# A change to a kernel

A Trainium2 kernel in raw Bass. Each change is traced through the code before it is run; then its result is given, and at the end why.

## The inputs

From the reference program:

~~~python
kernel_name = 'mk_early_fusion_d1_tok_img768_r4_c4f79b'
~~~

The reference program's inputs, by name, type and shape:

~~~text
x: float32 [4, 3, 96, 96]
txt: float32 [4, 512, 192]
L0_tok_curve: int32 [256, 2]
L0_tok_proj_w: float32 [192, 3]
L0_tok_proj_b: float32 [192]
L0_attn_Wq: float32 [192, 768]
L0_attn_Wk: float32 [192, 768]
L0_attn_Wv: float32 [192, 384]
L0_attn_Wg: float32 [192, 384]
L0_attn_Wo: float32 [384, 192]
L0_attn_gn_weight: float32 [384]
L0_attn_gn_bias: float32 [384]
L0_ffn_P: float32 [8, 192, 16]
L0_ffn_C: float32 [8, 64, 16]
L0_ffn_W1: float32 [8, 64, 16, 32]
L0_ffn_b1: float32 [8, 64, 32]
L0_ffn_W2: float32 [8, 64, 32, 16]
L0_ffn_b2: float32 [8, 64, 16]
L0_ffn_G1: float32 [128, 64]
L0_ffn_g1b: float32 [64]
L0_ffn_G2: float32 [64, 192]
L0_ffn_g2b: float32 [192]
~~~

## The kernel

This version passes the check below. Parts that the changes do not touch are left out, as marked.

~~~python
from contextlib import ExitStack
import concourse.bass as bass
from concourse import mybir
F32 = mybir.dt.float32
BF16 = mybir.dt.bfloat16
I32 = mybir.dt.int32
ALU = mybir.AluOpType
ACT = mybir.ActivationFunctionType
AXX = mybir.AxisListType.X
P = 128
B, CIN, IMG = 4, 3, 96
NPATCH, TXT, D = 256, 512, 192
D2 = D - P
T = NPATCH + TXT
CH = T // P
# ... lines 16 to 21 left out
S, R, M, TOPK, HID, GH = 8, 16, 64, 4, 32, 64
BLK = 512
NBLK = B * T // BLK
# ... lines 25 to 29 left out
JBANK, PBANK, TBANK, WBANK, YBANK = 2, 3, 4, 5, 7
# ... lines 31 to 35 left out
def fused_layer(nc, t):
    out = t["out"]
    w1_parts = nc.dram_tensor("w1_parts", (3, P, M * HID), BF16, kind="Internal").ap()
    b1_parts = nc.dram_tensor("b1_parts", (3, P, P), BF16, kind="Internal").ap()
    z_parts = nc.dram_tensor("z_parts", (3, P, B * T), BF16, kind="Internal").ap()
    w_parts = nc.dram_tensor("w_parts", (2, 2, 2, 4, 8, 4, B * T), BF16, kind="Internal").ap()
    w_rows = nc.dram_tensor("w_rows", (2, M, NBLK, 2, BLK), F32, kind="Internal").ap()
    with ExitStack() as ctx:
# ... lines 44 to 49 left out
        h = sb("h", [P, TILES, D])
# ... lines 51 to 59 left out
        zT = sb("zT", [P, B * T])
        cblk = sb("cblk", [P, S * M])
        pw = sb("pw", [P, 2, P])
        wo = sb("wo", [P, VP, D])
# ... lines 64 to 71 left out
        top8 = sb("top8", [P, S, 8])
        norm = sb("norm", [P, 2, 2, S])
# ... lines 74 to 77 left out
        with ExitStack() as region:
            x2 = alloc(region, "x2", [P, 4, D])
            sc = alloc(region, "sc", [P, S, M + 4])
            mr = alloc(region, "mr", [P, S, M + 4])
            wr = alloc(region, "wr", [P, 2, P])
            g2 = alloc(region, "g2", [P, D])
            zr = alloc(region, "zr", [P, BLK])
            zp = alloc(region, "zp", [P, 3, BLK], BF16)
# ... lines 86 to 88 left out
            zp2 = alloc(region, "zp2", [P, 3, BLK], BF16)
            alloc(region, "spare", [P, 120])
            x2T = alloc(region, "x2T", [P, 2, BLK])
            wT_even = alloc(region, "wT_even", [P, 4, BLK])
            dist = alloc(region, "dist", [P, S * M + S * TOPK])
            wn = alloc(region, "wn", [P, S, M])
# ... lines 95 to 100 left out
        with ExitStack() as region:
            ysum = alloc(region, "ysum", [P, 4, BLK])
            dist2 = alloc(region, "dist2", [P, 2, S * M + S * TOPK])
            mr2 = alloc(region, "mr2", [P, 2, S, M + 4])
            wp2 = alloc(region, "wp2", [P, 2, 3, 2, P], BF16)
            zst = alloc(region, "zst", [P, 2, 4, BLK], BF16)
            wst = alloc(region, "wst", [P, 2, 2, BLK], BF16)
            g2b = alloc(region, "g2b", [P, D])
        with ExitStack() as region:
            w1f = alloc(region, "w1f", [P, M * HID])
            w1p = alloc(region, "w1p", [P, 3, M * HID], BF16)
# ... lines 112 to 122 left out
            wblk = alloc(region, "wblk", [B * CIN + 1, B * D])
        gap_b = ctx.enter_context(nc.sbuf_tensor("region_b", [P, 2 * HALF * VP * P], F32))
        with ExitStack() as region:
# ... lines 126 to 141 left out
            xnT = zT[:, 3 * BLK:5 * BLK].rearrange("p (b x n) -> p b x n", b=2, x=4)
            xim = t1q[0:IMG, :, :, :].rearrange("p h a n -> p (h a n)")[:, 0:B * CIN * IMG]
            picked = pT[:, :, :, :].rearrange("p a h d -> p (a h d)")[:, 0:B * CIN * IMG]
        with ExitStack() as region:
            w1st = alloc(region, "w1st", [P, S, M * HID], BF16)
            ring = alloc(region, "ring", [P, RING, BLK])
            wbc = alloc(region, "wbc", [P, 4, 2, BLK])
            wT_odd = alloc(region, "wT_odd", [P, 4, BLK])
# ... lines 150 to 153 left out
            zq = (ring[:, 8:13, :].rearrange("p a n -> p (a n)").bitcast(BF16)[:, 0:9 * BLK]
# ... lines 155 to 157 left out
        ps = ctx.enter_context(nc.psum_tensor("ps", [P, 8 * 512], F32))
        def bank(n, a=0, b=512, p0=0, p1=P):
            return ps[p0:p1, n * 512 + a:n * 512 + b]
        block = ctx.enter_context(nc.Block())
        names = ("zeroed ld_img ld_text ld_row ld_col ld_wblk ld_q ld_k ld_vg ld_rope0 ld_rope1 ld_small ld_osc fill_set ld_mid ld_late ld_ones ld_final ld_bias ld_sel ld_w1 ld_scr0 ld_scr1 st_w1 st_z hot seen picked_s pix_t pixt_s img image "
# ... lines 163 to 166 left out
                 "w_stored r_stored zst_ld wst_ld spread0 spread1 spread2 spread3 w2_lo w2_hi s_full s_copied t_full wT_done "
# ... lines 168 to 211 left out
        def load_w1(eng, a):
            lo = 4 * a
            what = "ld_scr1" if a else "ld_scr0"
            for n, k in enumerate((0, 1, 0, 2, 0, 1)):
                eng.dma_start(w1st[R * n:R * n + R, lo:lo + 4, :],
                              w1_parts[k, 4 * a * R:4 * a * R + 4 * R, :]
                              .rearrange("(s r) n -> r s n", r=R)).then_inc(s[what], 16)
            for k in range(3):
                eng.dma_start(w1st[96 + k:97 + k, lo:lo + 4, :],
                              b1_parts[k, 64 * a:64 * a + 64, :]
                              .rearrange("(o s a) n -> o s (a n)", o=1, s=4)).then_inc(s[what], 16)
        @block.sync
        def _(sp):
# ... lines 225 to 232 left out
            def load_wcat(what, a, b):
                sp.dma_start(wcat[:, 0, a:b], t["wcat"][0:P, a:b]).then_inc(s[what], 16)
                for x in range(2):
                    sp.dma_start(wcat[D2 * x:D2 * x + D2, 1, a:b], t["wcat"][P:D, a:b]).then_inc(s[what], 16)
# ... lines 237 to 242 left out
            load_wcat("ld_k", QK, 2 * QK)
            sp.dma_start(vscale[:, :, :], t["vscale"]).then_inc(s["ld_small"], 16)
            sp.dma_start(causal[:, :], t["causal"]).then_inc(s["ld_small"], 16)
            sp.dma_start(halves[:, :], t["halves"]).then_inc(s["ld_small"], 16)
            load_wcat("ld_vg", 2 * QK, 2 * QK + 2 * HV)
            sp.dma_start(oscale[:, :, :, :], t["oscale"]).then_inc(s["ld_osc"], 16)
            sp.dma_start(rope[:, 2:CH, :, :], t["rope"][:, 2:CH, :, :]).then_inc(s["ld_rope1"], 16)
            sp.dma_start(ropek[:, :, :], t["ropek"]).then_inc(s["ld_rope1"], 16)
            for dst, src in ((gnw[:, :], t["gnw"]), (gnb[:, :], t["gnb"]),
                             (wo[:, :, :], t["wo"].rearrange("(c p) e -> p c e", p=P)),
                             (pw[:, 0, :], t["pw"][0:P, :]), (pw[0:D2, 1, :], t["pw"][P:D, :]),
                             (cblk[:, :], t["cblk"])):
                sp.dma_start(dst, src).then_inc(s["ld_mid"], 16)
            sp.dma_start(w1f[:, :], t["w1"]).then_inc(s["ld_w1"], 16)
            sp.dma_start(b1f[:, :], t["b1"]).then_inc(s["ld_w1"], 16)
            sp.dma_start(w_parts[:, :, :, :, :, 3, :].rearrange("j a t r m n -> (j a t r m) n").bitcast(F32),
                         t["zeros"].to_broadcast([S * M // 2, B * T // 2])).then_inc(s["zeroed"], 16)
            sp.wait_ge(s["w1_lo"], 1)
            for k in range(3):
                sp.dma_start(w1_parts[k], w1p[:, k, :]).then_inc(s["st_w1"], 16)
                sp.dma_start(b1_parts[k], b1p[:, k, :]).then_inc(s["st_w1"], 16)
            def store_z(blk):
                sp.wait_ge(s["z_lo"], blk + 1)
                sp.dma_start(z_parts[:, :, blk * BLK:blk * BLK + BLK].rearrange("k p n -> p k n"),
                             z_parts_of(blk)).then_inc(s["st_z"], 16)
            def store_rows(tile):
                sp.wait_ge(s["wT_done"], tile + 1)
                blk, col = divmod(tile, 4)
                for jj in range(2):
                    sp.dma_start(w_rows[:, :, blk, jj, col * P:col * P + P].rearrange("a m n -> (a m) n"),
                                 gates_of(tile)[:, 2 + jj, :]).then_inc(s["r_stored"], 16)
            def store_gates(tile):
                sp.wait_ge(s["lo_done"], LENT + tile + 1)
                for k in range(3):
                    sp.dma_start(w_parts[:, :, :, :, :, k, tile * P:tile * P + P].rearrange("j a t r m n -> (a t r m) j n"),
                                 wp_of(tile)[:, k, :, :]).then_inc(s["w_stored"], 16)
            def load_z(m):
                blk, a = divmod(m, 2)
                if m >= 2:
                    sp.wait_ge(s["two_full"], 16 * (m - 1))
                if a == 0:
# ... lines 284 to 291 stand in the diff
                if i >= 2:
                    sp.wait_ge(s["duo_w"], 8 * (i - 1))
                v = [w_parts[j, a, kt, :, :, :, blk * BLK:blk * BLK + BLK].rearrange("r m k n -> (r m k) n") for j in range(2)]
                sp.dma_start(wst[:, i % 2, 0, :], v[0]).then_inc(s["wst_ld"], 16)
                sp.dma_start(wst[32:P, i % 2, 1, :], v[1][0:96, :]).then_inc(s["wst_ld"], 16)
                sp.dma_start(wst[0:32, i % 2, 1, :], v[1][96:P, :]).then_inc(s["wst_ld"], 16)
            def load_w2(i, half):
                if i > 0:
                    sp.wait_ge(s["second_done"], 8 * (i - 1) + 4 * half + 4)
                sp.dma_start(w2cur[:, 4 * half:4 * half + 4, :, :].rearrange("p q j r -> p (q j r)"),
                             t["w2"][i % 4, :, 512 * half:512 * half + 512]).then_inc(s["w2_hi" if half else "w2_lo"], 16)
            def spread(g):
                i, n, blk, a, kt = place(g)
                sp.wait_ge(s["r_stored"], 32 * (4 * blk + 4))
                if g >= 4:
                    sp.wait_ge(s["two_done"], g - 3)
                    sp.wait_ge(s["tri_done"], g - 3)
                m = 32 * kt + 4 * n
                sp.dma_start(wbc[:, g % 4, :, :].rearrange("p j n -> p (j n)"),
                             w_rows[a, m:m + 4, blk, :, :].rearrange("m j n -> m (j n)")
                             .rearrange("(o m) n -> o m n", o=1).to_broadcast([HID, 4, 2 * BLK])).then_inc(s[f"spread{g % 4}"], 16)
            def store_out(blk):
                sp.wait_ge(s["fin_h"], 2 * blk + 2)
                for x in range(2):
                    sp.dma_start(out[2 * (blk // 3) + x, (blk % 3) * 2 * P:(blk % 3) * 2 * P + 2 * P, :]
                                 .rearrange("(k p) e -> p k e", p=P),
                                 h[:, blk * 4 + x:blk * 4 + 4:2, :]).then_inc(s["stored"], 16)
            store_rows(0)
            store_gates(0)
            store_rows(1)
            store_gates(1)
            def load_ones(m):
                sp.dma_start(zst[96:99, m, :, :].rearrange("p b n -> p (b n)").bitcast(F32),
                             t["ones"][:, 1024 * m:1024 * m + 1024]).then_inc(s["ld_ones" if m else "ld_late"], 16)
            store_z(0)
            sp.wait_ge(s["st_w1"], 96)
            sp.wait_ge(s["g_full"], PAIRS)
            load_w1(sp, 0)
            store_rows(2)
            sp.wait_ge(s["aq"], TILES)
            sp.wait_ge(s["ak"], TILES)
            attention_over(sp)
            sp.wait_ge(s["wo_s"], PAIRS // 2)
            sp.dma_start(sel[:, :, :].rearrange("p q n -> p (q n)").bitcast(F32), t["sel"]).then_inc(s["ld_sel"], 16)
            store_rows(3)
            store_gates(2)
            store_gates(3)
            sp.dma_start(b2w[:, :, :], t["b2"]).then_inc(s["ld_late"], 16)
            load_w2(0, 0)
            load_w2(0, 1)
            spread(0)
            sp.wait_ge(s["yg_t"], 2)
            load_ones(0)
            sp.wait_ge(s["st_z"], 16)
            load_z(0)
            spread(1)
            sp.wait_ge(s["yg_t"], 4)
            sp.wait_ge(s["zeroed"], 16)
            load_gates(0)
            spread(2)
            spread(3)
            load_ones(1)
            finals = ((g1[:, :], t["g1"]), (g1b[0:GH, 0:1], t["g1b"]), (g1b[GH:P, 0:1], t["g1b"]),
                      (g2[0:GH, :], t["g2"][0:GH, :]), (g2[GH:P, :], t["g2"][0:GH, :]))
            for g in range(GROUPS):
                i, n = divmod(g, 8)
                tile = i + LEAD
                if 0 < g < GROUPS - 3:
                    spread(g + 3)
                if n == 1 and i > 0:
                    load_w2(i, 1)
                if n == 2 and i + 1 < NIT and (i + 1) % 4 != 0:
                    load_gates(i + 1)
                if n == 4 and i + 1 < NIT and (i + 1) % 4 == 0:
                    load_gates(i + 1)
                if n == (3 if i else 6) and i % 2 == 0 and i + 2 < NIT:
                    load_z(i // 2 + 1)
                if n == 5 and i % 4 == 1 and i > 1:
                    store_out(i // 4 - 1)
                if n in (3, 4) and i == 0:
                    store_z(n - 2)
                if n == 7 and i == 0:
                    load_w1(sp, 1)
                if n >= 3 and i == 1:
                    dst, src = finals[n - 3]
                    sp.dma_start(dst, src).then_inc(s["ld_final"], 16)
                if n == 0 and i == 2:
                    sp.dma_start(g2b[:, :], t["g2"][GH:GH + 1, :].to_broadcast([P, D])).then_inc(s["ld_bias"], 16)
                if n == 6 and i in (4, 8, 12):
                    store_z(i // 4 + 2)
                if n == 6 and i + 1 < NIT:
                    load_w2(i + 1, 0)
                if i % 2 == 0 and n == 7 and tile < TILES:
                    store_rows(tile - 1)
                if i % 2 == 1 and tile <= TILES:
                    if n == 0:
                        store_gates(tile - 2)
                    if n == 1:
                        store_rows(tile - 1)
                    if n == 2:
                        store_gates(tile - 1)
            store_out(NBLK - 1)
            sp.wait_ge(s["stored"], 16 * 2 * NBLK)
        @block.tensor
        def _(pe):
            def keep_warm(n, to, cols=512):
                for _ in range(n):
                    pe.matmul(bank(to, 0, cols), vn[:, 0, 0:2, :].rearrange("p e v -> p (e v)"),
                              vn[:, :, :, :].rearrange("p a e v -> p (a e v)")[:, 0:cols], start=True, stop=True)
            pe.wait_ge(s["fill_set"], 1)
            keep_warm(3, 7)
            pe.wait_ge(s["ld_img"], 16)
            pe.wait_ge(s["hot"], 1)
            for n in range(2):
                for k in range(3):
                    mm = pe.matmul(bank(3 * n + k, 0, 384), row_hot[:, n * P:n * P + P],
                                   xim[:, 384 * k:384 * k + 384], start=True, stop=True)
                mm.then_inc(s["seen"], 1)
            def turn_pix(n):
                pe.wait_ge(s["picked_s"], n + 1)
                pe.transpose(bank(6 + n, 0, P, 0, B * CIN + 1), pix[:, n, :], ident[:, :]).then_inc(s["pix_t"], 1)
            def image(n, k):
                pe.wait_ge(s["pixt_s"], n + 1)
                pe.matmul(bank(2 * n + k, 0, 384), pixT[:, n, :], wblk[:, 384 * k:384 * k + 384],
                          start=True, stop=True).then_inc(s["img"], 1)
            keep_warm(2, 7)
# ... lines 418 to 433 left out
            def whole(to, k, x, col, n):
                for a in range(0, n, 512):
                    w = min(512, n - a)
                    pe.matmul(bank(to + a // 512, 0, w), xnT[:, k % 2, x, :], wcat[:, 0, col + a:col + a + w],
                              start=True, stop=False)
            def rest(to, step, k, col, n):
                for a in range(0, n, 512):
                    w = min(512, n - a)
                    for x in range(2):
                        mm = pe.matmul(bank(to + step * x + a // 512, 0, w), xnT[D2 * x:D2 * x + D2, k % 2, 2 + x, :],
# ... lines 444 to 574 left out
                    pe.wait_ge(s["st_out"], sums_before(k))
                if 0 < k < CH:
                    pe.wait_ge(s["flip_s"], 2 * k)
                for g in range(VP):
                    for part in range(2 if k % CH else 1):
                        for e in range(2):
                            o = bank(4 + x, g * P, g * P + P, e * DV, e * DV + DV)
                            if part == 0:
                                mm = pe.matmul(o, vn[:, x, 2 * g + e, :], pT[:, x, 2 * g + e, :], start=True,
                                               stop=(k % CH == 0))
                            else:
                                mm = pe.matmul(o, state[:, 1 if k < CH else k % 2, x, 2 * g + e, :], qT[:, (2 * g + e) // 3, (2 * g + e) % 3 * 2 + x, :],
                                               start=False, stop=True)
                mm.then_inc(s["at_full"], 1)
            def gn_mean(bb, to):
                pe.wait_ge(s["ld_small"], 16 * 3)
                pe.wait_ge(s["gn_in"], bb + 1)
                pe.matmul(bank(to, 0, 12), halves[:, :], gmv[:, 2 * bb:2 * bb + 2, :, :].rearrange("p b g k -> p (b g k)"),
                          start=True, stop=True).then_inc(s["gn_m"], 1)
            def gn_spread(bb, to):
                pe.wait_ge(s["gn_dev"], bb + 1)
                pe.matmul(bank(to, 0, 6), halves[:, :], gtmp[:, 1, :, :].rearrange("p b g -> p (b g)"),
                          start=True, stop=True).then_inc(s["gn_v"], 1)
            def wo_pair(k, to):
                if k >= PAIRS // 2:
                    pe.wait_ge(s["yg_t"], k - PAIRS // 2 + 1)
                elif k % 2:
                    pe.wait_ge(s["yg_o"], k // 2 + 1)
                else:
                    pe.wait_ge(s["yg_e"], k // 2 + 1)
                v = outs(2 * k, 2 * k + 2)
                for x in range(2):
                    for g in range(VP):
                        mm = pe.matmul(bank(to, x * D, x * D + D), v[:, x, g, :], wo[:, g, :], start=(g == 0),
                                       stop=(g == VP - 1))
                mm.then_inc(s["wo_s"], 1)
            def turn_x2(k, to):
                pe.wait_ge(s["x2_d"], k + 1)
                for x in range(2):
                    n = 2 * (k % 2) + x
                    pe.transpose(bank(to, x * P, x * P + P), x2[:, n, 0:P], ident[:, :])
                    mm = pe.transpose(bank(to, 256 + x * P, 256 + x * P + P, 0, D2), x2[:, n, P:D], ident[:, :])
                mm.then_inc(s["x2_t"], 1)
            def project_z(blk, to):
                pe.wait_ge(s["x2_e"], 2 * blk + 2)
# ... lines 620 to 626 stand in the diff
                for g in range(4):
                    mm = pe.transpose(bank(to, g * P, g * P + P),
                                      wn[:, 2 * g:2 * g + 2, :].rearrange("p s m -> p (s m)"), ident[:, :])
                mm.then_inc(s["t_full"], 1)
            xn_turn(0)
            keep_warm(2, 4, 128)
            pe.wait_ge(s["image"], 4)
            pe.wait_ge(s["ld_q"], 16 * 3)
            for k in range(PAIRS):
                p = k - 1
                last = p >= 0
                if last:
                    turn(p, 0)
                if last and p > 0 and flips(p - 1):
                    turn_state(p - 1)
                if k == 11:
                    pe.wait_ge(s["res"], 5)
                    turn_gates(1, 7)
                queries(k, 0)
                queries(k, 1)
                if last:
                    turn(p, 1)
                query_rests(k)
                if k == 7:
                    gn_mean(0, 7)
                if k == 9:
                    turn_x2(0, 7)
                if k == 10:
                    pe.wait_ge(s["res"], 3)
                    scores(1, 7)
                if k == 11:
                    pe.wait_ge(s["wT_done"], 2)
                    scores(2, 7)
                if last:
                    heads(p, 0)
                    heads(p, 1)
                if k == 9:
                    pe.wait_ge(s["x2_e"], 1)
                    turn_x2(1, 7)
                keys(k)
# ... lines 667 to 671 left out
                if k == 9:
                    project_z(0, 7)
# ... lines 674 to 719 left out
            def keep_clock(n, to=7):
                for _ in range(n):
                    pe.matmul(bank(to), ident[:, :], cblk[:, :], start=True, stop=True)
# ... lines 723 to 738 left out
            project_z(1, 7)
# ... lines 740 to 745 left out
            project_z(2, 7)
# ... lines 747 to 749 left out
            scores(LEAD, PBANK)
# ... lines 751 to 761 left out
            def first(g, j):
                i, n, blk, a, kt = place(g)
                to = (0, 1, JBANK, TBANK)[j]
                col = kt * (32 * HID) + n * P
                return pe.matmul(bank(to), w1st[0:99, 4 * a + j, col:col + P], zst[0:99, (i // 2) % 2, j, :],
                                 start=True, stop=True)
            def duo_firsts(g):
                if g % 16 == 0:
                    pe.wait_ge(s["zst_ld"], 96 * (g // 16 + 1))
# ... lines 771 to 813 left out
                                  rows[:, j, :], start=True, stop=False, skip_group_check=True)
                pe.wait_ge(s["duo_done"], g + 1)
                pe.wait_ge(s["two_done"], g + 1)
                pe.wait_ge(s["tri_done"], g + 1)
                for j in range(4):
                    mm = pe.matmul(bank(YBANK, 0, 512, 32 * j, 32 * j + 32), w2cur[:, n, j, :],
                                   ring[:, (4 * g + j) % RING, :],
                                   start=False, stop=(n == 7 and kt == 1 and a == 1), skip_group_check=True)
                mm.then_inc(s["second_done"], 1)
            def first_final(blk, to):
                if blk == 0:
                    pe.wait_ge(s["ld_final"], 16 * 5)
                pe.wait_ge(s["y_kept"], blk + 1)
                for half in range(2):
                    mm = pe.matmul(bank(to, 0, 2 * P, GH * half, GH * half + GH), g1[:, :],
                                   ysum[:, blk % 2, half * 2 * P:half * 2 * P + 2 * P],
                                   start=True, stop=True, skip_group_check=True)
                mm.then_inc(s["u_full"], 1)
            def second_final(blk, half, to):
                pe.wait_ge(s["u_done"], blk + 1)
                if 2 * blk + half > 0:
                    pe.wait_ge(s["fin_h"], 2 * blk + half)
                for n in range(2):
                    mm = pe.matmul(bank(to, n * D, n * D + D), uT[GH * half:GH * half + GH, n * P:n * P + P],
                                   g2[GH * half:GH * half + GH, :], start=True, stop=True)
                mm.then_inc(s["o_full"], 1)
            duo_firsts(0)
            duo_gates(0)
            tri_first(0)
            two_first(0)
            for g in range(GROUPS):
                i, n = divmod(g, 8)
                tile = i + LEAD
                if i in (4, 8, 12):
                    later = i // 4 + 2
                    if n == 0:
                        pe.wait_ge(s["wT_done"], tile - 1)
                        pe.wait_ge(s["s_copied"], tile + 1)
                        turn_x2(2 * later, PBANK)
                    if n == 1:
                        pe.wait_ge(s["x2_e"], 2 * later + 1)
                        turn_x2(2 * later + 1, PBANK)
                    if n == 2:
                        project_z(later, PBANK)
                    if n == 4:
                        pe.wait_ge(s["z_e"], later + 1)
                if n == 4 and tile + 1 < TILES:
                    pe.wait_ge(s["wT_done"], tile if i % 2 else tile - 1)
                    if i > 4:
                        pe.wait_ge(s["fin_h"], 2 * ((i - 1) // 4))
                    if i == 2:
                        keep_clock(1, PBANK)
                    scores(tile + 1, PBANK)
                if g + 1 < GROUPS:
                    duo_firsts(g + 1)
                    tri_first(g + 1)
                if i % 2 == 0 and tile < TILES:
                    if n == 5:
                        pe.wait_ge(s["s_copied"], min(TILES, tile + 2))
                        turn_gates(tile - 1, PBANK)
                    if n == 7:
                        pe.wait_ge(s["wT_done"], tile)
                        turn_gates(tile, PBANK)
                if g >= 2 and g % 16 != 2:
                    second(g - 2)
                if i % 4 == 1 and i > 1:
                    if n == 0:
                        pe.wait_ge(s["wT_done"], min(TILES, tile))
                        first_final(i // 4 - 1, PBANK)
                    if n == 2:
                        second_final(i // 4 - 1, 0, PBANK)
                    if n == 3:
                        second_final(i // 4 - 1, 1, PBANK)
                if g + 1 < GROUPS:
                    duo_gates(g + 1)
                    two_first(g + 1)
                if g % 16 == 2:
                    second(g - 2)
            second(GROUPS - 2)
            second(GROUPS - 1)
            first_final(NBLK - 1, PBANK)
            pe.wait_ge(s["duo_done"], GROUPS)
            second_final(NBLK - 1, 0, WBANK)
            second_final(NBLK - 1, 1, WBANK + 1)
        @block.scalar
        def _(act):
            act.wait_ge(s["fill_set"], 1)
            act.activation(act_carrier[:, :], act_carrier[:, :], ACT.Sqrt)
            def pix_out(n):
                act.wait_ge(s["pix_t"], n + 1)
                act.copy(pixT[:, n, :], bank(6 + n, 0, P, 0, B * CIN + 1)).then_inc(s["pixt_s"], 1)
            def image_out(m, n, k):
                act.wait_ge(s["img"], m)
                act.copy(h[:, 12 * k + 2 * n:12 * k + 2 * n + 2, :],
                         bank(2 * n + k, 0, 384).rearrange("p (b e) -> p b e", b=2)).then_inc(s["image"], 1)
            pix_out(0)
            image_out(1, 0, 0)
            pix_out(1)
            image_out(2, 1, 0)
            def ln_root(n, a, b):
                act.wait_ge(s["ln_var"], n)
                act.activation(lns[:, 3, a:b], lns[:, 2, a:b], ACT.Sqrt).then_inc(s["ln_std"], 1)
            ln_root(1, 0, 2)
            image_out(3, 0, 1)
            image_out(4, 1, 1)
            def xn_out(k):
                act.wait_ge(s["xn_t"], k + 1)
                if k > 1:
                    act.wait_ge(s["g_full"], k - 1)
                act.copy(xnT[:, k % 2, :, :], bank(7).rearrange("p (x n) -> p x n", x=4)).then_inc(s["xn_e"], 1)
            def keep(k, x):
                if not plain(k):
                    return
                act.wait_ge(s["turned"], turns_before(k) + x + 1)
                if k > 0:
                    act.wait_ge(s["at_full"], 2 * (k - 1) + x + 1)
                col = 4 * 512 + x * QK
                act.copy(kT[:, x, :, :].rearrange("p h n -> p (h n)"), ps[:, col:col + QK]).then_inc(s["kept"], 1)
            def keep_state(k, x):
# ... lines 933 to 982 left out
            def z_out(blk, at):
                act.wait_ge(s["z_s"], blk + 1)
                act.copy(zT[:, blk * BLK:blk * BLK + BLK], bank(at)).then_inc(s["z_e"], 1)
            def z_high(blk):
# ... lines 987 to 991 left out
                act.copy(z_parts_of(blk)[:, 0, :], zT[:, blk * BLK:blk * BLK + BLK]).then_inc(s["z_hi"], 1)
# ... lines 993 to 995 left out
            def copy_scores(tile, at):
# ... lines 997 to 999 left out
                act.copy(sc[:, :, 0:M], bank(at).rearrange("p (s m) -> p s m", m=M)).then_inc(s["s_copied"], 1)
# ... lines 1001 to 1099 left out
            z_out(2, 7)
            z_high(1)
            z_high(2)
            act.activation(act_carrier[:, :], ident[:, 0:1], ACT.Gelu_apprx_tanh)
            z_mid(1)
            copy_scores(LEAD, PBANK)
            z_mid(2)
            def keep_y(blk):
                act.wait_ge(s["second_done"], 32 * blk + 32)
                if blk >= 2:
                    act.wait_ge(s["u_full"], blk - 1)
                act.copy(ysum[:, blk % 2, :], bank(YBANK)).then_inc(s["y_kept"], 1)
            def final_gelu(blk, at):
                act.wait_ge(s["u_full"], blk + 1)
                if blk == 0:
                    act.wait_ge(s["ld_final"], 16 * 5)
                if blk > 0:
                    act.wait_ge(s["o_full"], 2 * blk)
                act.activation(uT, bank(at, 0, 2 * P), ACT.Gelu_apprx_tanh,
                               bias=g1b[:, 0:1]).then_inc(s["u_done"], 1)
            for g in range(GROUPS):
                i, n = divmod(g, 8)
                slot = (4 * g) % RING
                tile = i + LEAD
                act.wait_ge(s["duo_full"], g + 1)
                act.activation(ring[:, slot:slot + 2, :].rearrange("p a n -> p (a n)"), ps[:, 0:2 * BLK],
                               ACT.Gelu_apprx_tanh).then_inc(s["duo_gelu"], 1)
                if i % 2 == 0 and n == 6 and tile < TILES:
                    keep_gates(tile - 1, PBANK)
                if i % 2 == 1 and n == 0 and tile <= TILES:
                    keep_gates(tile - 1, PBANK)
                if i % 4 == 0 and i > 0 and n == 2:
                    keep_y(i // 4 - 1)
                act.wait_ge(s["tri_full"], g + 1)
                act.activation(ring[:, slot + 3, :], bank(TBANK), ACT.Gelu_apprx_tanh).then_inc(s["tri_gelu"], 1)
                act.wait_ge(s["two_full"], g + 1)
                act.activation(bank(JBANK), bank(JBANK), ACT.Gelu_apprx_tanh).then_inc(s["two_gelu"], 1)
                if i in (4, 8, 12):
                    later = i // 4 + 2
                    if n == 0:
                        x2_out(2 * later, PBANK)
                    if n == 1:
                        x2_out(2 * later + 1, PBANK)
                    if n == 2:
                        z_out(later, PBANK)
                        z_high(later)
                    if n == 4:
                        z_mid(later)
                if n == 1 and i % 4 == 1 and i > 1:
                    final_gelu(i // 4 - 1, PBANK)
                if i % 2 == 0 and n == 3 and tile < TILES:
                    pair_exps(tile)
                if i == 2 and n == 3:
                    ln_root(6, 12, 24)
                if n == 4 and tile + 1 < TILES:
                    copy_scores(tile + 1, PBANK)
            keep_y(NBLK - 1)
            final_gelu(NBLK - 1, PBANK)
        @block.vector
        def _(dve):
            links = [0]
            def link(ins):
                links[0] += 1
                ins.then_inc(s["dchain"], 1)
                dve.wait_ge(s["dchain"], links[0])
            link(dve.memset(pix[:, :, :], 1.0))
            dve.wait_ge(s["ld_row"], 16 * 2)
            dve.tensor_scalar(row_hot[:, :], curve_bc[:, :, 1], iota_p[0:IMG, 0:1], None, ALU.is_equal).then_inc(s["hot"], 1)
            dve.wait_ge(s["ld_col"], 16 * 2)
            link(dve.tensor_copy(curve_f[:, :, :], curve_n[:, :, :]))
            for n in range(2):
                ins = dve.tensor_scalar(col_hot[:, n, :], iota_x[:, :], curve_f[:, n, 0:1], None, ALU.is_equal)
            link(ins)
            for n in range(2):
                dve.wait_ge(s["seen"], n + 1)
                link(dve.tensor_tensor(picked.rearrange("p (k b x) -> p k b x", k=3, x=IMG),
                                       ps[:, 3 * n * 512:(3 * n + 3) * 512].rearrange("p (k f) -> p k f", k=3)[:, :, 0:384]
                                       .rearrange("p k (b x) -> p k b x", x=IMG),
                                       _mid2(col_hot[:, n, :], 3, 4), ALU.mult))
                dve.tensor_reduce(pix[:, n, 0:B * CIN], picked.rearrange("p (n x) -> p n x", x=IMG), AXX,
                                  ALU.add).then_inc(s["picked_s"], 1)
                dve.wait_ge(s["picked_s"], n + 1)
            def tile_stats(tiles):
                for tile in tiles:
                    dve.bn_stats(stats[:, tile, :], h[:, tile, :]).then_inc(s["st1"], 1)
            texts = [tile for tile in range(TILES) if tile % 12 >= 4]
            dve.wait_ge(s["image"], 1)
            tile_stats(range(2))
            def variances(a, b):
# ... lines 1189 to 1195 left out
                link(dve.tensor_scalar(l1, l1, 1.0 / D, EPS, ALU.mult, ALU.add))
# ... lines 1197 to 1207 left out
            def xn_make(k):
                if k > 0:
                    dve.wait_ge(s["xn_t"], k)
                for x in range(2):
# ... lines 1212 to 1214 left out
                    ins = dve.tensor_scalar(xn[:, 2 + x, :].rearrange("p (a d) -> p a d", a=2), _mid(h[:, n, P:D], 2), mean[:, n:n + 1],
# ... lines 1216 to 1358 left out
            def residual(k, at):
                dve.wait_ge(s["wo_s"], k + 1)
                v = h[:, 2 * k:2 * k + 2, :].rearrange("p a e -> p (a e)")
                dve.tensor_tensor(v, bank(at, 0, 2 * D), v, ALU.add).then_inc(s["res"], 1)
# ... lines 1363 to 1366 left out
            def z_rest(blk):
# ... lines 1368 to 1370 left out
                dve.tensor_tensor(zr[:, :], zT[:, blk * BLK:blk * BLK + BLK], z_parts_of(blk)[:, 0, :],
# ... lines 1372 to 1378 left out
            def largest(tile, g0, g1):
# ... lines 1380 to 1383 left out
                for g in range(g0, g1):
                    ins = dve.max(top8[:, g, :], sc[:, g, 0:M])
                if g1 < S:
# ... lines 1387 to 1390 left out
            def mark(tile, g0, g1):
# ... lines 1392 to 1397 left out
                if g1 == S:
                    ins.then_inc(s["t_mr"], 1)
            def normaliser(tile):
                dve.wait_ge(s["e_done"], tile + 1)
                dve.wait_ge(s["p_w"], LENT + before(tile))
                dve.tensor_reduce(norm[:, tile % 2, 0, :], dist_of(tile)[:, S * M:].rearrange("p (s k) -> p s k", k=TOPK), AXX,
# ... lines 1404 to 1406 left out
            def chosen_exps(tile):
                dve.wait_ge(s["t_mr"], LENT + tile + 1)
                dve.wait_ge(s["e_done"], tile + 1)
                dve.scalar_tensor_tensor(mr_of(tile)[:, :, 0:M], mr_of(tile)[:, :, 0:M], TAKEN,
                                         dist_of(tile)[:, 0:S * M].rearrange("p (s m) -> p s m", m=M),
# ... lines 1412 to 1428 left out
            for k in range(PAIRS):
# ... lines 1430 to 1435 left out
                if k == 10:
                    residual(2, 7)
                    mark(0, 0, S)
# ... lines 1439 to 1457 left out
                if k == 10:
                    chosen_exps(0)
                    normaliser(0)
                    largest(1, 0, S)
                if k == 11:
                    largest(2, 0, S)
                    mark(2, 0, S)
# ... lines 1465 to 1479 left out
                if k == 10:
                    residual(3, 7)
                    mark(1, 0, S)
# ... lines 1483 to 1513 left out
                if k == 9:
                    dve.wait_ge(s["wo_s"], 2)
                    dve.memset(sc[:, :, M:M + 4], FILLER)
                    largest(0, 0, S)
# ... lines 1518 to 1521 left out
            largest(3, 0, S)
            mark(3, 0, S)
# ... lines 1524 to 1543 left out
            largest(4, 0, S)
            gate_mul(9)
            mark(4, 0, S)
# ... lines 1547 to 1551 left out
            largest(LEAD, 0, S)
# ... lines 1553 to 1556 left out
            def finish(blk, half, at):
# ... lines 1558 to 1560 left out
                dve.tensor_tensor(v, bank(at, 0, 2 * D), v, ALU.add).then_inc(s["fin_h"], 1)
            for g in range(GROUPS):
# ... lines 1563 to 1577 left out
                if i % 4 == 1 and i > 1 and n in (2, 3):
                    finish(i // 4 - 1, n - 2, PBANK)
# ... lines 1580 to 1589 left out
                if n in (0, 1) and tile < TILES:
                    mark(tile, 3 * n + 3, min(S, 3 * n + 6))
# ... lines 1592 to 1603 left out
        def _(pool):
# ... lines 1605 to 1608 left out
            def rest_of_w1(c):
                a = c * BLK
                pool.tensor_tensor(w1f[:, a:a + BLK], w1f[:, a:a + BLK], w1p[:, 0, a:a + BLK], ALU.subtract)
            def low_of_w1(c):
                a = c * BLK
                pool.tensor_tensor(w1p[:, 2, a:a + BLK], w1f[:, a:a + BLK], w1p[:, 1, a:a + BLK], ALU.subtract)
# ... lines 1615 to 1651 left out
            def z_rest(blk):
# ... lines 1653 to 1655 left out
                pool.tensor_tensor(zr[:, :], zT[:, blk * BLK:blk * BLK + BLK], z_parts_of(blk)[:, 0, :],
# ... lines 1657 to 1660 left out
            def distances(tile):
# ... lines 1662 to 1665 left out
                pool.tensor_tensor(dist_of(tile)[:, 0:S * M].rearrange("p (s m) -> p s m", m=M), sc[:, :, 0:M],
                                   _last(top8[:, :, 0], M), ALU.subtract)
                pool.tensor_tensor(dist_of(tile)[:, S * M:].rearrange("p (s k) -> p s k", k=TOPK), top8[:, :, 0:TOPK],
                                   _last(top8[:, :, 0], TOPK), ALU.subtract).then_inc(s["p_dist"], 1)
            def weights(tile):
# ... lines 1671 to 1674 left out
                pool.tensor_tensor(wn[:, :, :], mr_of(tile)[:, :, 0:M], _last(norm[:, tile % 2, 1, :], M), ALU.mult).then_inc(s["p_w"], 1)
# ... lines 1676 to 1797 left out
def _mid2(v, n, m):
    return v.rearrange("p (o q d) -> p o q d", o=1, q=1).to_broadcast([v.shape[0], n, m, v.shape[1]])
def _last(v, n):
    return v.rearrange("p (d o) -> p d o", o=1).to_broadcast([v.shape[0], v.shape[1], n])
def _bcast(v, n):
    return v.rearrange("(o n) c -> o n c", o=1).to_broadcast([n, v.shape[0], v.shape[1]])
def constants():
    import numpy as np
    pos = np.arange(T, dtype=np.float64)
    half = DQK // 2
    inv = 1.0 / 10000.0 ** (np.arange(half) / half)
    angle = (pos[:, None] * inv[None, :].astype(np.float32)).astype(np.float32).astype(np.float64)
    zeta = (np.arange(half) + half) / DQK
    grow = zeta[None, :] ** (pos[:, None] / 512.0)
    tabs = []
    for decay in (grow, 1.0 / grow):
        c, sn = np.cos(angle) * decay, np.sin(angle) * decay
        tabs += [np.concatenate([c, c], 1), np.concatenate([-sn, sn], 1)]
    rope = np.stack(tabs, 1).reshape(CH, P, 4, P).transpose(1, 0, 2, 3)
    rope[:, :, 0:2, :] = np.stack(tabs[0:2], 1).reshape(CH, P, 2, P).transpose(3, 0, 2, 1)
    ropek = np.stack(tabs[2:4], 1).reshape(CH, P, 2, P)[CH - 1].transpose(2, 1, 0)
    gamma = 1.0 - 2.0 ** (-(5.0 + np.arange(H)))
    row = (1 - gamma[:, None] ** (pos[None, :] + 1)) / (1 - gamma[:, None])
    osc = gamma[:, None] ** pos[None, :] / np.sqrt(row) * DQK ** -0.5
    osc = np.repeat(osc.reshape(VP, 2, 1, T), DV, 2).reshape(VP, P, CH, P).transpose(1, 2, 0, 3)
    vsc = (gamma[None, :] ** -pos[:, None]).reshape(CH, P, H).transpose(1, 0, 2)
    sel = np.zeros((4, 32, 2, 4, HID), np.uint16)
    for m in range(8):
        sel[:, 4 * m:4 * m + 3, m // 4, m % 4, :] = 0x3F80
    halves = np.kron(np.eye(2), np.ones((DV, DV))) / DV
    f = np.float32
    return {"rope": rope.astype(f), "ropek": ropek.astype(f), "oscale": osc.astype(f), "vscale": vsc.astype(f),
            "causal": np.triu(np.ones((P, P))).astype(f), "ident": np.eye(P, dtype=f),
            "sel": sel.reshape(P, 2 * P).view(f), "halves": halves.astype(f),
            "zeros": np.zeros((1, B * T // 2), f), "iota_p": np.arange(P, dtype=f)[:, None], "iota_x": np.tile(np.arange(IMG, dtype=f), (P, 1)),
            "ones": np.full((3, 2048), 0x3F803F80, dtype=np.uint32).view(f)}
def layouts(i):
    import numpy as np
    g = {k: np.asarray(v) for k, v in i.items()}
    f = np.float32
    wblk = np.zeros((B * CIN + 1, B * D), f)
# ... lines 1839 to 1847 stand in the diff
        if k % 4 >= 2:
            v = v.transpose(0, 1, 3, 2, 4)
        lo = R * (k // 4)
        w2[k // 4, :, :, k % 4, :, lo:lo + R] = v.reshape(2, 8, P, R)
    w2 = w2.transpose(0, 1, 4, 2, 3, 5)
    w1 = g["L0_ffn_W1"].transpose(0, 2, 1, 3).copy()
    b1 = g["L0_ffn_b1"].copy()
    for k in (2, 3, 6, 7):
        w1[k] = w1[k].reshape(R, M // 4, 4, HID).transpose(0, 1, 3, 2).reshape(R, M, HID)
        b1[k] = b1[k].reshape(M // 4, 4, HID).transpose(0, 2, 1).reshape(M, HID)
    b2 = np.zeros((2, M, 4, 32), f)
    for k in range(S):
        lo = R * (k // 4)
        b2[k // 4, :, k % 4, lo:lo + R] = g["L0_ffn_b2"][k]
    g1 = g["L0_ffn_G1"].reshape(2, 4, R, GH).transpose(1, 0, 2, 3)
    return {
        "x": g["x"], "txt": g["txt"], "curve": g["L0_tok_curve"], "wblk": wblk,
# ... lines 1865 to 1871 stand in the diff
    }
def kernel(**inputs):
    import concourse.bacc as bacc
    import numpy as np
    from concourse.bass_utils import run_bass_kernel_spmd
    nc = bacc.Bacc("TRN2", target_bir_lowering=False, num_devices=1)
    arrays, aps = {}, {}
    for name, a in {**layouts(inputs), **constants()}.items():
        a = np.ascontiguousarray(a)
        arrays[f"in_{name}"] = a
        aps[name] = nc.dram_tensor(f"in_{name}", a.shape, mybir.dt.from_np(a.dtype), kind="ExternalInput").ap()
    aps["out"] = nc.dram_tensor("out_h", (B, T, D), F32, kind="ExternalOutput").ap()
    fused_layer(nc, aps)
    r = run_bass_kernel_spmd(nc, [arrays], core_ids=[0])
    return r.results[0]["out_h"]
~~~

## The check

Each version is built for the chip and then run in the instruction-level simulator with its race detector on. The run must end, and the outputs must be finite and agree with the reference within bounds. A version can fail by a data race, a semaphore race, a deadlock, NaN or inf, wrong values, a read of memory that it has not written, or a refusal by the build. The simulator fills memory that was never written with NaN and refuses most reads of bytes that still belong to an earlier tile.

## Change 1, to the kernel above

~~~diff
--- before.py
+++ after.py
@@ -284,8 +284,8 @@
                     sp.wait_ge(s["st_z"], 16 * blk + 16)
                 for n, k in enumerate((0, 0, 1, 0, 2, 1)):
                     sp.dma_start(zst[R * n:R * n + R, m % 2, :, :],
-                                 z_parts[k, a * (4 * R):a * (4 * R) + 4 * R, blk * BLK:blk * BLK + BLK]
-                                 .rearrange("(j r) n -> r j n", r=R)).then_inc(s["zst_ld"], 16)
+                                 z_parts[k, :, blk * BLK:blk * BLK + BLK]
+                                 .rearrange("(j a r) n -> a r j n", a=2, r=R)[a]).then_inc(s["zst_ld"], 16)
             def load_gates(i):
                 _, _, blk, a, kt = place(8 * i)
                 sp.wait_ge(s["w_stored"], 48 * min(TILES, 4 * blk + 4))
@@ -620,7 +620,10 @@
                 pe.matmul(bank(to), pw[:, 0, :], x2T[:, 0, :], start=True, stop=False)
                 pe.matmul(bank(to), pw[0:D2, 1, :], x2T[0:D2, 1, :], start=False, stop=True).then_inc(s["z_s"], 1)
             def scores(tile, to):
-                mm = pe.matmul(bank(to), zT[:, tile * P:tile * P + P], cblk[:, :], start=True, stop=True)
+                for j in range(4):
+                    q = 32 * j
+                    mm = pe.matmul(bank(to, j * P, j * P + P), zT[q:q + 32, tile * P:tile * P + P],
+                                   cblk[q:q + 32, j * P:j * P + P], start=True, stop=True)
                 mm.then_inc(s["s_full"], 1)
             def turn_gates(tile, to):
                 pe.wait_ge(s["p_w"], LENT + tile + 1)
@@ -1839,9 +1842,9 @@
     for b in range(B):
         wblk[CIN * b:CIN * b + CIN, D * b:D * b + D] = g["L0_tok_proj_w"].T
         wblk[B * CIN, D * b:D * b + D] = g["L0_tok_proj_b"]
-    cblk = np.zeros((S, R, 4, 2, M), f)
+    cblk = np.zeros((4, 2, R, 4, 2, M), f)
     for k in range(S):
-        cblk[k, :, k % 4, k // 4, :] = g["L0_ffn_C"][k].T
+        cblk[k % 4, k // 4, :, k % 4, k // 4, :] = g["L0_ffn_C"][k].T
     w2 = np.zeros((2, 2, 8, 4, P, 32), f)
     for k in range(S):
         v = g["L0_ffn_W2"][k].reshape(2, 8, 4, HID, R)
@@ -1865,7 +1868,7 @@
         "wcat": np.concatenate([g["L0_attn_Wq"], g["L0_attn_Wk"], g["L0_attn_Wv"], g["L0_attn_Wg"]], 1),
         "wo": g["L0_attn_Wo"], "gnw": g["L0_attn_gn_weight"].reshape(VP, P).T,
         "gnb": g["L0_attn_gn_bias"].reshape(VP, P).T,
-        "pw": g["L0_ffn_P"].transpose(1, 0, 2).reshape(D, S * R), "cblk": cblk.reshape(P, S * M),
+        "pw": g["L0_ffn_P"].reshape(2, 4, D, R).transpose(2, 1, 0, 3).reshape(D, S * R), "cblk": cblk.reshape(P, S * M),
         "w1": w1.reshape(P, M * HID), "b1": b1.reshape(P, P),
         "w2": w2.reshape(4, P, 1024), "b2": b2.reshape(P, 4, 32), "g1": g1.reshape(P, GH),
         "g1b": g["L0_ffn_g1b"].reshape(GH, 1), "g2": np.concatenate([g["L0_ffn_G2"], g["L0_ffn_g2b"][None]], 0),
~~~

### Trace

1. The diff in order.
 - `load_z`: the DRAM source in `z_parts` changes from 64 contiguous rows at `a * 64` to `"(j a r) n -> a r j n"` with index `[a]`. The destination `zst` and `zst_ld` are unchanged.
 - `scores`: one K=128 matmul, N=512, becomes four K=32 matmuls, N=128 each. They read `zT` and `cblk` at partitions 0, 32, 64, 96 and write columns 0, 128, 256, 384 of one bank. `s_full` gets one increment, on the last.
 - `layouts`, `cblk`: rows are reordered from k to (k % 4, k // 4).
 - `layouts`, `pw`: columns are reordered in the same spirit.

2. Does the new row order agree everywhere? `L0_ffn_P` is (S, D, R). `reshape(2, 4, D, R)` indexes a = k // 4, j = k % 4, and `transpose(2, 1, 0, 3)` gives (D, j, a, R). The column is 32j + 16a + r. For k=0 that is 0..15; for k=4, 16..31; for k=5 (j=1, a=1), 48..63; for k=7, 112..127. `project_z` contracts over D, so the rows of `zT` carry exactly this order.

3. `cblk` is (4, 2, 16, 4, 2, 64), with row 32j + 16a + r and column 128j + 64a + m. The integer indices leave a (R, M) view, which is the shape of `C[k].T`. The total is 128 x 512, so `reshape(P, S * M)` holds. For k=5, rows 48..63 carry columns 192..255. The column formula is the old one, so the order of heads in `sc` stays.

4. Can the sliced contraction drop a nonzero product? Columns 128j..128j+127 are nonzero only in rows 32j..32j+31. Slice j=0 covers k=0 and 4; slice j=3 covers k=3 and 7, at rows 96..127 and columns 384..511. The rest of the full product was zero. Mathematically the scores are the same.

5. `load_z` at m=0 gives blk=0, a=0: for j, r the source row is 32j + r, which is k=j. At m=1, a=1: row 32j + 16 + r, which is k=4+j. At m=11, blk=5, a=1: columns 2560..3071 of the same rows. Per DMA the source is [16, 4, 512] and the destination `zst[16n:16n+16, m % 2, :, :]` is [16, 4, 512]. The rearrangement is on the DRAM side, so the partition-step rule for an SBUF operand is not engaged. Is a row read before it is stored? `wait_ge(s["st_z"], 16 * blk + 16)` at a=0 precedes it, and each `store_z` writes all 128 rows of the block in its three parts. For a=1 the same queue has already made that wait. This closes.

6. Does another consumer depend on the old order of `zT` rows? `z_high` and both `z_rest` functions work row by row, as does `store_z`. `keep_clock` reads `cblk` only to occupy the array. `w1st` is loaded by `w1_parts` rows 64a..64a+63, still in order of k, and meets `zst` by (a, j). `first` uses `w1st[0:99, 4 * a + j]` against `zst[..., j, :]`, which is k = 4a + j on both sides. This agrees with step 5.

7. Are the new operands legal? Stationary: `zT[q:q+32, 128 columns]`; moving: `cblk[q:q+32, 128 columns]`; both start at the same partition, 0, 32, 64 or 96, and K=32. The output is 128 partitions x 128 fp32, inside one 2 KiB bank. The TensorE page of the Trainium skill allows row positions 0/32/64/96. No illegal operand shows.

8. Does `start=True` four times in one bank lose data? Each clears the written bits of the whole bank over four quadrants, but not the data. Every matmul is a closed group with `stop=True` and none accumulates later. Slice 0 keeps its values when slices 1 to 3 clear bits. The numbers survive this.

9. Do the four writes stand apart in time? Successive instructions are j=0 on array rows 0..31, j=1 on 32..63, j=2 on 64..95 and j=3 on 96..127. There is no wait between them. The TensorE page states that such row tiles run concurrently, starting about 4 ns apart. With N=128, each streams for far longer than 4 ns, so their output phases overlap.

10. Which bank and quadrants do they write? For `scores(LEAD, PBANK)`, `bank(3, j * P, j * P + P)` is ps columns 1536..1663, 1664..1791, 1792..1919 and 1920..2047, all partitions 0..127. That is bank 3, quadrants 0 to 3, for every j. For `scores(1, 7)` it is bank 7 four times. Disjoint columns do not separate them: the Trainium skill's PSUM page says different row tiles may not access one bank at the same time, that software must keep them apart, and that such writes into one bank x quadrant raise the collision error at four or more fp32 columns. Here each has 128.

11. Could in-order matmul completion close this? The same TensorE account says completion is monotone while the matmuls overlap; a bank is shared while they stream, so order of completion does not keep accesses apart. The old `scores` used the whole array in one instruction and had no second row tile. `second` writes four tiles too, but at partitions `32 * j`, which are column tiles on disjoint quadrants. `second_final(NBLK - 1, 0, WBANK)` and `(…, 1, WBANK + 1)` put their two row halves in different banks. The new pattern has neither separation.

12. Does the semaphore change? `mm.then_inc(s["s_full"], 1)` fires once per call on the last matmul, and matmuls complete in program order, so `copy_scores` sees the same count per tile and no early release. No deadlock and no altered count appears. Waits before each call, such as `wT_done` before `scores(2, 7)`, are untouched.

13. Weighing: layout, sources, values and counts agree. What remains is four concurrent row tiles into one bank x quadrant with nothing between them, at every `scores` call, early ones included. Its detection depends on the checker following the row-tile rule; the schedule itself always produces the conflict. The forecast is a PSUM bank conflict.

Verdict before the run: it fails with a data race (chance of passing: 27 in 100).

### Result

The version failed with a data race.

~~~text
PsumBankConflict: PSUM bank conflict (core 0): PE WRITE(ps) and the earlier PE WRITE(ps) both use PSUM bank 7, partitions 0-31, and nothing orders them: the earlier instruction is PE instruction #959 and engine PE is only synchronized with PE instructions through #922. PSUM collision: two Tensor Engine matmuls from different row tiles (stationary operands at SBUF partitions 0 and 32, tiling mode 32x128) write the same PSUM bank quadrant (partitions 0-127 and 0-127) without ordering. The PE array runs different row tiles of one tiling mode concurrently; on trn2 this is NRT error 1004 (PSUM_COLLISION) at 4 or more fp32 columns per matmul and silently wrong sums at 1-2 columns.
Prior Instruction I-2636 :  PE Matmult wait:S[z_e]>=1 out=[dt.float32@ps_set+3584:[[4096, 128], [1, 128]]] in=[dt.float32@cblk_set:[[512, 32], [1, 128]], dt.float32@zT_set:[[3072, 32], [1, 128]]] start_tensor_calc=True stop_tensor_calc=True tile_size=(32, 128) tile_position=(0, 0) 
Current Instruction I-2637 :  PE Matmult out=[dt.float32@ps_set+3712:[[4096, 128], [1, 128]]] in=[dt.float32@cblk_set+16512:[[512, 32], [1, 128]], dt.float32@zT_set+98304:[[3072, 32], [1, 128]]] start_tensor_calc=True stop_tensor_calc=True tile_size=(32, 128) tile_position=(32, 0) 
~~~

## Trying a fix

Step 10 found this fault: slices j=0 and j=1 of `scores`, instructions I-2636 and I-2637 at `tile_position` (0, 0) and (32, 0), write bank 7, with PE synchronized only through #922. A completion wait must separate successive slices.

~~~diff
--- before.py
+++ after.py
@@ -165,5 +165,5 @@
                  "gn_in gn_m gn_dev gn_v gn_var gn_std gn_done yn yn_dve h_b yg_e yg_o yg_t wo_s res "
                  "x2_d x2_t x2_e z_s z_e z_hi z_r z_mid z_lo b_hi b_r b_mid "
-                 "w_stored r_stored zst_ld wst_ld spread0 spread1 spread2 spread3 w2_lo w2_hi s_full s_copied t_full wT_done "
+                 "w_stored r_stored zst_ld wst_ld spread0 spread1 spread2 spread3 w2_lo w2_hi s_full s_copied t_full wT_done slice_done "
                  "t_top t_mr p_dist e_done n_done p_em p_w hi_done r_done mid_done lo_done "
                  "duo_full duo_gelu duo_w duo_done two_full two_gelu two_done tri_full tri_gelu tri_done "
@@ -620,7 +620,12 @@
                 pe.matmul(bank(to), pw[:, 0, :], x2T[:, 0, :], start=True, stop=False)
                 pe.matmul(bank(to), pw[0:D2, 1, :], x2T[0:D2, 1, :], start=False, stop=True).then_inc(s["z_s"], 1)
+            slices = [0]
             def scores(tile, to):
                 for j in range(4):
                     q = 32 * j
+                    if j > 0:
+                        slices[0] += 1
+                        mm.then_inc(s["slice_done"], 1)
+                        pe.wait_ge(s["slice_done"], slices[0])
                     mm = pe.matmul(bank(to, j * P, j * P + P), zT[q:q + 32, tile * P:tile * P + P],
                                    cblk[q:q + 32, j * P:j * P + P], start=True, stop=True)
~~~

Each of the first three slices now raises `slice_done` on completion, and PE waits for it before the next slice, so no two row tiles meet in the bank. `s_full` still rises once, on the last slice. The count runs across all calls in issue order. The risks are one more semaphore, whose total rests on left-out lines, and a conflict between a slice and another `scores` call or matmul in that bank; printed waits likely order those. Chance of passing: 86 in 100.

The patched version passed the check.

The run confirms that a completion wait between slices satisfies the check, and that the reordered `pw`, `cblk` and `load_z` source give values within bounds together; none was tested alone, and the patched version was not run on a chip. The patch cures the fault: within a `scores` call, PE waits for each slice to complete before it starts the next. It keeps the K=32 split and gives up the overlap of the four row tiles.

## Why change 1 failed

The rule is in the Trainium skill's PSUM page: matmuls from different row tiles may not write one bank x quadrant at the same time, and software must order them. Before the change, one full-array matmul per `scores` call left no second row tile. A chip would meet this fault too: that page measured the error at 4 or more fp32 columns, and each slice has 128. This kernel on a chip: not run.

The trace in hindsight. The forecast was right, by the right cause. Steps 9 to 11 decided it, and they hold. Step 6 rested partly on left-out lines: the bodies of `z_high` and both `z_rest` are only partly printed.

The first result settles step 13's open doubt, whether the checker follows the row-tile rule: it does. The patched version then ran to the end with the new row order in place, so its pass bears out the layout argument of steps 2 to 6 for the whole, though not for each hunk alone.

To carry over. When one full-K matmul is split into matmuls of smaller K at different start partitions, check that no two row tiles of one tiling mode without ordering write the same PSUM bank and quadrant. Disjoint columns and closed `start`/`stop` groups do not separate them; different banks do, and so does a wait on the earlier matmul's completion.
